# A change to a kernel

A Trainium2 kernel in Tile. Each change is traced through the code before it is run; then its result is given, and at the end why.

## The inputs

The reference program's inputs, by name, type and shape:

~~~text
x: float32 [128, 128, 256]
adj: int32 [128, 128, 128]
L0_gnn_W: float32 [256, 256]
L0_gnn_a_src: float32 [4, 64]
L0_gnn_a_dst: float32 [4, 64]
L1_gnn_weight: float32 [3, 256, 256]
L1_gnn_w_ih: float32 [768, 256]
L1_gnn_w_hh: float32 [768, 256]
L1_gnn_b_ih: float32 [768]
L1_gnn_b_hh: float32 [768]
L2_gnn_adj: float32 [1]
L2_gnn_weight: float32 [4, 256, 256]
L2_gnn_bias: float32 [256]
L3_gnn_W: float32 [256, 256]
L3_gnn_a: float32 [1, 512]
~~~

## The kernel

This version passes the check below.

~~~python
from contextlib import ExitStack
import concourse.bass as bass
import concourse.tile as tile
from concourse import mybir
from concourse.bass import ts
from concourse.masks import make_identity
from concourse._compat import with_exitstack
F32 = mybir.dt.float32
BF16 = mybir.dt.bfloat16
I32 = mybir.dt.int32
AF = mybir.ActivationFunctionType
ALU = mybir.AluOpType
AX = mybir.AxisListType
P = 128
N = 128
D = 256
C = D // P
H, F = 4, 64
L = 3
R = 4
G = 4
EPS = 1e-5
SLOPE = 0.2
NEG = -1e30
@with_exitstack
def kernel_body(ctx: ExitStack, tc: tile.TileContext, a: dict, out: bass.AP):
    nc = tc.nc
    x, adj = a["x"], a["adj"]
    B = x.shape[0]
    NG = B // G
    cp = ctx.enter_context(tc.tile_pool(name="const", bufs=1))
    sp = ctx.enter_context(tc.tile_pool(name="work", bufs=1))
    pp = ctx.enter_context(tc.tile_pool(name="psum", bufs=4, space=bass.MemoryType.PSUM))
    def bank(*shape, tag="ps"):
        t = pp.tile([P, 512], F32, tag=tag, name=tag)
        n = 1
        for s in shape:
            n *= s
        if len(shape) == 1:
            return t[:, :n]
        names = "abcd"[: len(shape)]
        sizes = {k: s for k, s in zip(names[1:], shape[1:])}
        return t[:, :n].rearrange(f"p ({' '.join(names)}) -> p {' '.join(names)}", **sizes)
    def matmul(ps, lhsT, rhs, start=True, stop=True):
        nc.tensor.matmul(ps, lhsT, rhs, start=start, stop=stop)
    def transpose(ps, src):
        nc.tensor.transpose(ps, src, ident)
    ident = cp.tile([P, P], F32, tag="ident", name="ident")
    make_identity(nc, ident)
    neghalf = cp.tile([P, G], F32, tag="neghalf", name="neghalf")
    nc.gpsimd.memset(neghalf, -0.5)
    negone = cp.tile([P, 1], F32, tag="negone", name="negone")
    nc.gpsimd.memset(negone, -1.0)
    unmet = cp.tile([P, NG], F32, tag="unmet", name="unmet")
    def load_inputs(g, graphs=None):
        graphs = slice(g * G, (g + 1) * G) if graphs is None else graphs
        xt = sp.tile([P, G, D], F32, tag="x0", name=f"x0_{g}", bufs=2)
        at = sp.tile([P, G, N], I32, tag="adj", name=f"adj_{g}", bufs=4)
        nc.sync.dma_start(xt, x[graphs].rearrange("g n d -> n g d"))
        nc.sync.dma_start(at, adj[graphs].rearrange("g n m -> n g m"))
        return xt, at
    w0 = cp.tile([P, C, D + 2 * H], F32, tag="w0", name="w0")
    nc.sync.dma_start(w0[:, :, :D], a["L0_gnn_W"].rearrange("(c p) o -> p c o", p=P))
    vec = sp.tile([P, 4, D], F32, tag="elu", name="vec", bufs=2)
    nc.sync.dma_start(vec[:, 0, :], a["L0_gnn_a_src"].rearrange("h f -> (h f)").partition_broadcast(P))
    nc.sync.dma_start(vec[:, 1, :], a["L0_gnn_a_dst"].rearrange("h f -> (h f)").partition_broadcast(P))
    nc.sync.dma_start(vec[:, 2, :], a["L3_gnn_a"][0, :D].partition_broadcast(P))
    nc.sync.dma_start(vec[:, 3, :], a["L3_gnn_a"][0, D:].partition_broadcast(P))
    queued = {0: load_inputs(0)}
    w1 = []
    for l, tag in enumerate(("hr", "xb", "x3T")):
        w1.append(sp.tile([P, C, D], F32, tag=tag, name=f"w1_{l}"))
        nc.scalar.dma_start(w1[l], a["L1_gnn_weight"][l].rearrange("(c p) o -> p c o", p=P))
    wih = []
    for e, tag in enumerate(("wh3", "x3")):
        wih.append(sp.tile([P, 3 * D], F32, tag=tag, name=f"wih_{e}"))
        nc.scalar.dma_start(wih[e], a["L1_gnn_w_ih"][e * P : (e + 1) * P, :])
    whh = cp.tile([P, C, 3 * D], F32, tag="whh", name="whh")
    nc.scalar.dma_start(whh, a["L1_gnn_w_hh"].rearrange("(c p) o -> p c o", p=P))
    bih = cp.tile([P, 3 * C], F32, tag="bih", name="bih")
    nc.scalar.dma_start(bih, a["L1_gnn_b_ih"])
    bhh = cp.tile([P, 3 * C], F32, tag="bhh", name="bhh")
    nc.scalar.dma_start(bhh, a["L1_gnn_b_hh"])
    w2 = cp.tile([P, R, C, D], F32, tag="w2", name="w2")
    nc.scalar.dma_start(w2, a["L2_gnn_weight"].rearrange("r (c p) o -> p r c o", p=P))
    b2 = cp.tile([P, D], F32, tag="b2", name="b2")
    nc.scalar.dma_start(b2, a["L2_gnn_bias"].partition_broadcast(P))
    w3 = cp.tile([P, C, D + 2], F32, tag="w3", name="w3")
    nc.scalar.dma_start(w3[:, :, :D], a["L3_gnn_W"].rearrange("(c p) o -> p c o", p=P))
    for c in range(C):
        for i in range(4):
            w, nh = (w0, H) if i < 2 else (w3, 1)
            prod = sp.tile([P, D], F32, tag="n", name=f"prod_{c}_{i}", bufs=2)
            nc.vector.tensor_mul(prod, w[:, c, :D], vec[:, i, :])
            lo = D + i % 2 * nh
            nc.vector.tensor_reduce(w[:, c, lo : lo + nh], prod.rearrange("p (h f) -> p h f", h=nh), AX.X, ALU.add)
    identb = cp.tile([P, P], BF16, tag="identb", name="identb")
    nc.vector.tensor_copy(identb, ident)
    picks = {}
    for S in (G * H, G):
        one = sp.tile([3 * S, S], F32, tag="pick", name=f"one_{S}", bufs=2)
        nc.vector.tensor_add(one, ident[: 3 * S, :S], ident[: 3 * S, S : 2 * S])
        nc.vector.tensor_add(one, one, ident[: 3 * S, 2 * S : 3 * S])
        picks[S] = cp.tile([3 * S, S, P], BF16, tag=f"pick{S}", name=f"pick_{S}")
        nc.vector.tensor_copy(picks[S], one.unsqueeze(2).to_broadcast([3 * S, S, P]))
    bhalf = cp.tile([P, 2 * C], F32, tag="bhalf", name="bhalf")
    nc.vector.tensor_add(bhalf, bih[:, : 2 * C], bhh[:, : 2 * C])
    nc.vector.tensor_scalar(bhalf, bhalf, 0.5, None, ALU.mult)
    bhn = cp.tile([P, C], F32, tag="bhn", name="bhn")
    nc.vector.tensor_scalar(bhn, bhh[:, 2 * C :], 0.5, None, ALU.mult)
    wc = cp.tile([P, L, C, 3 * D], F32, tag="wc", name="wc")
    def fold_weights():
        for l in range(L):
            w1T = sp.tile([P, C, D], F32, tag="agT", name=f"w1T_{l}", bufs=4)
            for e in range(C):
                ps = bank(C, P)
                for c in range(C):
                    transpose(ps[:, c, :], w1[l][:, c, ts(e, P)])
                nc.scalar.copy(w1T[:, e, :].rearrange("p (c d) -> p c d", c=C), ps)
            for c in range(C):
                for lo, hi in ((0, 512), (512, 3 * D)):
                    ps = bank(hi - lo)
                    for e in range(C):
                        matmul(ps, w1T[:, e, ts(c, P)], wih[e][:, lo:hi], start=e == 0, stop=e == C - 1)
                    nc.vector.tensor_copy(wc[:, l, c, lo:hi], ps)
    def transposed(src, tag, name, bufs=1):
        t = sp.tile([P, C, G * N], F32, tag=tag, name=name, bufs=bufs)
        for c in range(C):
            ps = bank(G, N)
            for g in range(G):
                transpose(ps[:, g, :], src[:, g, ts(c, P)])
            nc.scalar.copy(t[:, c, :].rearrange("p (g n) -> p g n", g=G), ps)
        return t
    def layernorm(y, tag, name, bufs=1):
        st = sp.tile([P, G, 6], F32, tag="st", name=f"st_{name}", bufs=2)
        mv = sp.tile([P, G, 2], F32, tag="mv", name=f"mv_{name}", bufs=2)
        rs = sp.tile([P, G], F32, tag="rs", name=f"rs_{name}", bufs=2)
        mr = sp.tile([P, G], F32, tag="mr", name=f"mr_{name}", bufs=2)
        o = sp.tile([P, G, D], F32, tag=tag, name=name, bufs=bufs)
        for g in range(G):
            nc.vector.bn_stats(st[:, g, :], y[:, g, :])
        for g in range(G):
            nc.vector.bn_aggr(mv[:, g, :], st[:, g, :])
        nc.vector.tensor_scalar(rs, mv[:, :, 1], EPS, None, ALU.add)
        nc.gpsimd.tensor_tensor(rs, rs, neghalf, ALU.pow)
        nc.vector.scalar_tensor_tensor(mr, mv[:, :, 0], -1.0, rs, ALU.mult, ALU.mult)
        for g in range(G):
            nc.scalar.activation(
                o[:, g, :], y[:, g, :], AF.Identity, bias=mr[:, g : g + 1], scale=rs[:, g : g + 1]
            )
        return o
    def residual_elu(h, xin, name):
        t = sp.tile([P, G, D], F32, tag="elu", name=f"elu_{name}", bufs=2)
        for k in range(0, G, 2):
            s = slice(k, k + 2)
            nc.vector.tensor_scalar(t[:, s], h[:, s], 0.0, None, ALU.min)
            nc.scalar.activation(t[:, s], t[:, s], AF.Exp)
            nc.vector.scalar_tensor_tensor(t[:, s], h[:, s], 0.0, t[:, s], ALU.max, ALU.add)
            nc.vector.scalar_tensor_tensor(h[:, s], t[:, s], -1.0, xin[:, s], ALU.add, ALU.add)
        return h
    def softmax_unscaled(em, nm, den, cols):
        nc.vector.scalar_tensor_tensor(em, em, SLOPE, em, ALU.mult, ALU.max)
        nc.vector.tensor_reduce(nm[:, cols], em, AX.X, ALU.max, negate=True)
        for r, i in enumerate(range(cols.start, cols.stop)):
            nc.scalar.activation(
                em[:, r, :], em[:, r, :], AF.Exp, bias=nm[:, i : i + 1], accum_out=den[:, i : i + 1]
            )
    def split(cols, name):
        g, h = cols.shape[1], cols.shape[2]
        t = sp.tile([P, 3, g, h], BF16, tag="split", name=f"split_{name}", bufs=2)
        r = sp.tile([P, g, h], F32, tag="rest", name=f"rest_{name}", bufs=2)
        nc.vector.tensor_copy(t[:, 0], cols)
        nc.vector.tensor_sub(r, cols, t[:, 0])
        nc.vector.tensor_copy(t[:, 1], r)
        nc.vector.tensor_sub(t[:, 2], r, t[:, 1])
        return t.rearrange("p k g h -> p (k g h)")
    def as_rows(cols, name):
        k = cols.shape[1]
        ps = pp.tile([P, 1024], BF16, tag="ps", name="psb")[:k, :N]
        nc.tensor.transpose(ps, cols, identb)
        rows = sp.tile([k, N], BF16, tag="rows", name=f"rows_{name}", bufs=2)
        nc.scalar.copy(rows, ps)
        return rows
    def absent(adj_t, name):
        nbias = sp.tile([P, G, N], F32, tag="nbias", name=f"nbias_{name}", bufs=2)
        nc.vector.tensor_scalar(nbias, adj_t, 0.0, NEG, ALU.is_le, ALU.mult)
        return nbias
    def head(st, inputs):
        g0 = st["g"]
        x0, adj_t = inputs()
        st["adj"] = adj_t
        if st["relations"] < R:
            above = sp.tile([P, G, N], F32, tag="adj_f", name=f"above_{g0}")
            nc.scalar.activation(above, adj_t, AF.Relu, bias=negone, accum_out=unmet[:, g0 : g0 + 1])
        nbias = absent(adj_t, f"0_{g0}")
        xT = transposed(x0, "x0T", f"x0T_{g0}")
        wh = sp.tile([P, G, D + 2 * H], F32, tag="wh0", name=f"wh0_{g0}")
        for g in range(G):
            ps = bank(D + 2 * H)
            for c in range(C):
                matmul(ps, xT[:, c, ts(g, N)], w0[:, c, :], start=c == 0, stop=c == C - 1)
            nc.scalar.copy(wh[:, g, :], ps)
        parts = split(wh[:, :, D + H :], f"0_{g0}")
        yield
        rows = as_rows(parts, f"0_{g0}")
        em = sp.tile([P, G, H, N], F32, tag="em", name=f"em0_{g0}")
        nm = sp.tile([P, G * H], F32, tag="nm", name=f"nm0_{g0}", bufs=2)
        den = sp.tile([P, G * H], F32, tag="den", name=f"den0_{g0}", bufs=2)
        for g in range(G):
            ps = bank(H, N)
            for h in range(H):
                matmul(ps[:, h, :], picks[G * H][:, g * H + h, :], rows)
            for h in range(H):
                nc.vector.scalar_tensor_tensor(
                    em[:, g, h, :], ps[:, h, :], wh[:, g, D + h : D + h + 1], nbias[:, g, :], ALU.add, ALU.add
                )
            softmax_unscaled(em[:, g], nm, den, slice(g * H, (g + 1) * H))
        yield
        y = sp.tile([P, G, D], F32, tag="y", name=f"y0_{g0}", bufs=3)
        for k in range(0, G, 2):
            aTs = []
            for g in range(k, k + 2):
                ps = bank(H, N)
                for h in range(H):
                    transpose(ps[:, h, :], em[:, g, h, :])
                aT = sp.tile([P, H, N], F32, tag="aT", name=f"aT0_{g0}_{g}", bufs=3)
                nc.vector.tensor_copy(aT, ps)
                aTs.append(aT)
            cols = slice(k * H, (k + 2) * H)
            nc.vector.reciprocal(den[:, cols], den[:, cols])
            ps = bank(2, H, F)
            for i, aT in enumerate(aTs):
                for h in range(H):
                    matmul(ps[:, i, h, :], aT[:, h, :], wh[:, k + i, ts(h, F)])
            nc.vector.tensor_tensor(
                y[:, k : k + 2, :].rearrange("p g (h f) -> p (g h) f", h=H),
                ps.rearrange("p g h f -> p (g h) f"),
                den[:, cols].unsqueeze(2).to_broadcast([P, 2 * H, F]),
                ALU.mult,
            )
            if k + 2 < G:
                yield
        residual_elu(y, x0, f"0_{g0}")
        st["x1"] = layernorm(y, "x1", f"x1_{g0}", bufs=2)
        edge = sp.tile([P, G, N], F32, tag="edge", name=f"edge_{g0}", bufs=2)
        nc.vector.tensor_scalar(edge, adj_t, 0.0, None, ALU.not_equal)
        st["edge"] = edge
        yield
    def neighbours(src, edge, c, name):
        agT = sp.tile([P, G * N], F32, tag="agT", name=name, bufs=4)
        ps = bank(G, N)
        for g in range(G):
            matmul(ps[:, g, :], src[:, g, :], edge[:, g, :])
        nc.vector.tensor_copy(agT, ps.rearrange("p g n -> p (g n)"))
        return agT
    def body(st):
        g0, x1, edge = st["g"], st["x1"], st["edge"]
        hT = transposed(x1, "hT", f"h0T_{g0}", bufs=3)
        agT = [neighbours(x1[:, :, ts(c, P)], edge, c, f"agT0{c}_{g0}") for c in range(C)]
        for l in range(L):
            last = l == L - 1
            hn = sp.tile([P, C, G * N], F32, tag="hT", name=f"h{l + 1}T_{g0}", bufs=3)
            ag_next = []
            def turn(c, hn=hn, ag_next=ag_next, l=l):
                ps = bank(G, N)
                for g in range(G):
                    transpose(ps[:, g, :], hn[:, c, ts(g, N)])
                hN = sp.tile([P, G, N], F32, tag="hN", name=f"h{l + 1}N{c}_{g0}", bufs=3)
                nc.scalar.copy(hN, ps)
                ag_next.append(neighbours(hN, edge, c, f"agT{l + 1}{c}_{g0}"))
            for c in range(C):
                parts = (
                    (0, (whh, wc[:, l])),
                    (1, (whh, wc[:, l])),
                    (2, (whh,)),
                    (2, (wc[:, l],)),
                )
                gates = [bank(G * N, tag="gate") for _ in parts]
                halves = ((0,), (1,)) if c == 0 else ((0, 1),)
                for ks in halves:
                    for ps, (sel, ws) in zip(gates, parts):
                        for k in ks:
                            for w in ws:
                                s = hT[:, k, :] if w is whh else agT[k]
                                matmul(
                                    ps, w[:, k, ts(sel * C + c, P)], s,
                                    start=k == 0 and w is ws[0], stop=k == C - 1 and w is ws[-1],
                                )
                    if len(ks) == 1 and ks[0] == 0 and l > 0:
                        yield
                        turn_last(1)
                rz = sp.tile([P, 2, G * N], F32, tag="rz", name=f"rz{l}{c}_{g0}", bufs=2)
                for sel in range(2):
                    b = bhalf[:, sel * C + c : sel * C + c + 1]
                    nc.scalar.activation(rz[:, sel, :], gates[sel], AF.Tanh, bias=b, scale=0.5)
                n = sp.tile([P, G * N], F32, tag="n", name=f"n{l}{c}_{g0}", bufs=2)
                nc.scalar.activation(n, gates[2], AF.Identity, bias=bhn[:, c : c + 1], scale=0.5)
                nc.vector.scalar_tensor_tensor(n, rz[:, 0, :], 1.0, n, ALU.add, ALU.mult)
                nc.vector.tensor_add(n, n, gates[3])
                nc.scalar.activation(n, n, AF.Tanh, bias=bih[:, 2 * C + c : 2 * C + c + 1])
                d = sp.tile([P, G * N], F32, tag="d", name=f"d{l}{c}_{g0}", bufs=2)
                nc.gpsimd.tensor_sub(d, hT[:, c, :], n)
                nc.vector.scalar_tensor_tensor(d, rz[:, 1, :], 1.0, d, ALU.add, ALU.mult)
                nc.vector.scalar_tensor_tensor(hn[:, c, :], d, 0.5, n, ALU.mult, ALU.add)
                if c == 0:
                    yield
            if not last:
                turn(0)
            turn_last = turn
            hT, agT = hn, ag_next
        st["h"] = hT
        yield
    def tail(st):
        g0, x1, hT, adj_t, relations = st["g"], st["x1"], st["h"], st["adj"], st["relations"]
        y = sp.tile([P, G, D], F32, tag="y", name=f"y1_{g0}", bufs=3)
        for c in range(C):
            ps = bank(G, N)
            for g in range(G):
                transpose(ps[:, g, :], hT[:, c, ts(g, N)])
            nc.vector.tensor_add(y[:, :, ts(c, P)], ps, x1[:, :, ts(c, P)])
        adj_f = sp.tile([P, G, N], F32, tag="adj_f", name=f"adj_f_{g0}")
        nc.gpsimd.tensor_copy(adj_f, adj_t)
        x2 = layernorm(y, "x2", f"x2_{g0}")
        xb = sp.tile([P, G, D], F32, tag="xb", name=f"xb_{g0}")
        for g in range(G):
            nc.gpsimd.tensor_add(xb[:, g, :], x2[:, g, :], b2)
        yield
        rel = sp.tile([P, G, relations, N], F32, tag="em3" if relations == 1 else "em", name=f"rel_{g0}", bufs=2 if relations == 1 else 1)
        ps = bank(G, N)
        for g in range(G):
            transpose(ps[:, g, :], adj_f[:, g, :])
        for r in range(relations):
            nc.vector.tensor_scalar(rel[:, :, r, :], ps, float(r + 1), None, ALU.is_equal)
        y = sp.tile([P, G, D], F32, tag="y", name=f"y2_{g0}", bufs=3)
        step = G // relations
        for k in range(0, G, step):
            hr = sp.tile([P, C, step, relations, N], F32, tag="hr", name=f"hr_{g0}_{k}")
            for c in range(C):
                ps = bank(step, relations, N)
                for g in range(k, k + step):
                    matmul(ps[:, g - k], x2[:, g, ts(c, P)], rel[:, g, :relations, :])
                nc.scalar.copy(hr[:, c], ps)
            if k + step == G:
                yield
            for pair in range(k, k + step, 2):
                graphs = range(pair, min(pair + 2, k + step))
                ps = bank(len(graphs), D)
                for i in graphs:
                    for r in range(relations):
                        for c in range(C):
                            matmul(
                                ps[:, i - pair, :],
                                hr[:, c, i - k, r, :],
                                w2[:, r, c, :],
                                start=r == 0 and c == 0,
                                stop=r == relations - 1 and c == C - 1,
                            )
                s = slice(graphs.start, graphs.stop)
                nc.vector.tensor_add(y[:, s, :], ps, xb[:, s, :])
        x3 = layernorm(y, "x3", f"x3_{g0}")
        nbias = absent(adj_t, f"3_{g0}")
        yield
        xT = transposed(x3, "x3T", f"x3T_{g0}")
        wh = sp.tile([P, G, D + 2], F32, tag="wh3", name=f"wh3_{g0}")
        for g in range(G):
            ps = bank(D + 2)
            for c in range(C):
                matmul(ps, xT[:, c, ts(g, N)], w3[:, c, :], start=c == 0, stop=c == C - 1)
            nc.scalar.copy(wh[:, g, :], ps)
        parts = split(wh[:, :, D + 1 :], f"3_{g0}")
        yield
        rows = as_rows(parts, f"3_{g0}")
        em = sp.tile([P, G, N], F32, tag="em3", name=f"em3_{g0}", bufs=2)
        nm = sp.tile([P, G], F32, tag="nm", name=f"nm3_{g0}", bufs=2)
        den = sp.tile([P, G], F32, tag="den", name=f"den3_{g0}", bufs=2)
        ps = bank(G, N)
        for g in range(G):
            matmul(ps[:, g, :], picks[G][:, g, :], rows)
        for g in range(G):
            nc.vector.scalar_tensor_tensor(
                em[:, g, :], ps[:, g, :], wh[:, g, D : D + 1], nbias[:, g, :], ALU.add, ALU.add
            )
        softmax_unscaled(em, nm, den, slice(0, G))
        nc.vector.reciprocal(den, den)
        yield
        aT = sp.tile([P, G, N], F32, tag="aT", name=f"aT3_{g0}", bufs=3)
        ps = bank(G, N)
        for g in range(G):
            transpose(ps[:, g, :], em[:, g, :])
        nc.scalar.copy(aT, ps)
        yield
        y = sp.tile([P, G, D], F32, tag="y", name=f"y3_{g0}", bufs=3)
        for k in range(0, G, 2):
            ps = bank(2, D)
            for g in range(k, k + 2):
                matmul(ps[:, g - k, :], aT[:, g, :], wh[:, g, :D])
            nc.vector.tensor_tensor(
                y[:, k : k + 2, :], ps, den[:, k : k + 2].unsqueeze(2).to_broadcast([P, 2, D]), ALU.mult
            )
        residual_elu(y, x3, f"3_{g0}")
        o = layernorm(y, "o", f"o_{g0}", bufs=2)
        st["store"](o)
        yield
    PERIOD = "bethbehbetbhthbbt"
    def start(g0):
        st = {"g": g0, "relations": 1}
        def inputs():
            got = queued.pop(g0)
            if g0 + 1 < NG:
                queued[g0 + 1] = load_inputs(g0 + 1)
            return got
        def store(o):
            nc.sync.dma_start(out[g0 * G : (g0 + 1) * G].rearrange("g n d -> n g d"), o)
        st["store"] = store
        return st, head(st, inputs)
    def step(gen):
        if gen is not None:
            next(gen, None)
    st, h = start(0)
    step(h)
    step(h)
    fold_weights()
    for _ in h:
        pass
    states = {0: st}
    t = e = None
    for p in range(NG + 2):
        b = body(states[p]) if p < NG else None
        e, t = t, tail(states.pop(p - 1)) if 0 < p <= NG else None
        h = None
        if p + 1 < NG:
            states[p + 1], h = start(p + 1)
        for which in PERIOD:
            step({"b": b, "h": h, "t": t, "e": e}[which])
    total = sp.tile([P, 1], F32, tag="total", name="total")
    nc.vector.tensor_reduce(total, unmet, AX.X, ALU.add)
    ones = sp.tile([P, 1], F32, tag="ones", name="ones")
    nc.vector.memset(ones, 1.0)
    ps = bank(1)
    matmul(ps[:1, :], total, ones)
    again = sp.tile([1, 1], I32, tag="again", name="again")
    nc.vector.tensor_scalar(again, ps[:1, :], 0.0, None, ALU.is_gt)
    redo = nc.values_load(again[:1, :1], min_val=0, max_val=1)
    with tc.If(redo > 0):
        with tc.For_i(0, B, G) as first:
            def inputs():
                return load_inputs("all", bass.ds(first, G))
            def store(o):
                nc.sync.dma_start(out[bass.ds(first, G)].rearrange("g n d -> n g d"), o)
            st = {"g": "all", "relations": R, "store": store}
            for stage in (lambda: head(st, inputs), lambda: body(st), lambda: tail(st)):
                for _ in stage():
                    pass
_INS = [
    "x", "adj", "L0_gnn_W", "L0_gnn_a_src", "L0_gnn_a_dst", "L1_gnn_weight", "L1_gnn_w_ih", "L1_gnn_w_hh",
    "L1_gnn_b_ih", "L1_gnn_b_hh", "L2_gnn_weight", "L2_gnn_bias", "L3_gnn_W", "L3_gnn_a",
]
_OUT = ((128, 128, 256), "float32")
def kernel(**inputs):
    import numpy as _np
    import concourse.bacc as _bacc
    import concourse.tile as _tile
    from concourse import mybir as _mybir
    from concourse.bass_utils import run_bass_kernel_spmd as _run
    laid = {name: _np.asarray(inputs[name]) for name in _INS}
    for name in ("L1_gnn_w_ih", "L1_gnn_w_hh", "L3_gnn_W"):
        laid[name] = laid[name].T
    for name in ("L1_gnn_b_ih", "L1_gnn_b_hh"):
        laid[name] = laid[name].reshape(-1, P).T
    nc = _bacc.Bacc("TRN2", target_bir_lowering=False, num_devices=1)
    arrays, args = {}, {}
    for name in _INS:
        v = _np.ascontiguousarray(laid[name])
        arrays[f"in_{name}_dram"] = v
        args[name] = nc.dram_tensor(
            f"in_{name}_dram", v.shape, _mybir.dt.from_np(v.dtype), kind="ExternalInput"
        ).ap()
    shape, dtype = _OUT
    out = nc.dram_tensor("out_0_dram", shape, _mybir.dt.from_np(_np.dtype(dtype)), kind="ExternalOutput").ap()
    with _tile.TileContext(nc) as tc:
        kernel_body(tc, args, out)
    r = _run(nc, [arrays], core_ids=[0])
    return r.results[0]["out_0_dram"]
~~~

## The check

Each version is built for the chip and then run in the instruction-level simulator with its race detector on. The run must end, and the outputs must be finite and agree with the reference within bounds. A version can fail by a data race, a semaphore race, a deadlock, NaN or inf, wrong values, a read of memory that it has not written, or a refusal by the build. The simulator fills memory that was never written with NaN and refuses most reads of bytes that still belong to an earlier tile. Tile gives a tile its slot at its first write; tiles of one tag take their slots in the order in which the code first writes them, while other ready work may be reordered; a deadlock over slots is found when the kernel is built. The race detector takes semaphore waits and drains, with what follows from them, as order. Queue order serves between TensorE's matmuls and transposes, except in the row-tile case below; on another engine it does not order a compute instruction's write after an earlier compute instruction's read, whatever the distance. It also counts as data races, when nothing orders them, two engines on one PSUM bank and 32-partition quadrant, reads included; two matmuls from different row tiles of one tiling mode into one bank and quadrant; and two Pool instructions in which different Q7 cores both read or both write the same 16 partitions, the cores being counted from each operand's start partition. A wait on an engine's compute instruction covers its earlier compute instructions. Most reads of SBUF or PSUM bytes last written under another tensor's name are refused, padding included.

## Change 1, to the kernel above

~~~diff
--- before.py
+++ after.py
@@ -18,6 +18,7 @@
 H, F = 4, 64
 L = 3
 R = 4
+Q = 32
 G = 4
 EPS = 1e-5
 SLOPE = 0.2
@@ -30,6 +31,7 @@
     NG = B // G
     cp = ctx.enter_context(tc.tile_pool(name="const", bufs=1))
     sp = ctx.enter_context(tc.tile_pool(name="work", bufs=1))
+    dp = ctx.enter_context(tc.tile_pool(name="scratch", bufs=2, space=bass.MemoryType.DRAM))
     pp = ctx.enter_context(tc.tile_pool(name="psum", bufs=4, space=bass.MemoryType.PSUM))
     def bank(*shape, tag="ps"):
         t = pp.tile([P, 512], F32, tag=tag, name=tag)
@@ -52,21 +54,44 @@
     negone = cp.tile([P, 1], F32, tag="negone", name="negone")
     nc.gpsimd.memset(negone, -1.0)
     unmet = cp.tile([P, NG], F32, tag="unmet", name="unmet")
-    def load_inputs(g, graphs=None):
-        graphs = slice(g * G, (g + 1) * G) if graphs is None else graphs
-        xt = sp.tile([P, G, D], F32, tag="x0", name=f"x0_{g}", bufs=2)
+    def squares(t, src):
+        for b in range(P // Q):
+            nc.sync.dma_start(
+                t[ts(b, Q)].rearrange("r (i s) -> r i s", s=Q),
+                src.rearrange("(i r) m -> r i m", r=Q)[:, :, ts(b, Q)],
+            )
+    def turned_squares(src, name):
+        a, b = src.shape[1], src.shape[2]
+        d = dp.tile([a * b * P, P], F32, tag="turn", name=f"d_{name}", bufs=4)
+        nc.sync.dma_start(d.rearrange("(a b p) m -> p a b m", a=a, b=b), src)
+        t = sp.tile([P, a * b * P], F32, tag="sq", name=f"sq_{name}", bufs=3)
+        squares(t, d)
+        return t
+    def load_adj(g, graphs):
         at = sp.tile([P, G, N], I32, tag="adj", name=f"adj_{g}", bufs=4)
+        nc.sync.dma_start(at, adj[graphs].rearrange("g n m -> n g m"))
+        return at
+    def load_rows(g, graphs):
+        xt = sp.tile([P, G, D], F32, tag="x0", name=f"x0_{g}")
         nc.sync.dma_start(xt, x[graphs].rearrange("g n d -> n g d"))
-        nc.sync.dma_start(at, adj[graphs].rearrange("g n m -> n g m"))
-        return xt, at
+        return xt
+    def load_x_squares(g, graphs):
+        t = sp.tile([P, C, G * N], F32, tag="sq", name=f"sq_x0_{g}", bufs=3)
+        for c in range(C):
+            squares(t[:, c, :], x[graphs].rearrange("g n d -> (g n) d")[:, ts(c, P)])
+        return t
+    def load_adj_squares(g, graphs):
+        t = sp.tile([P, G * N], I32, tag="adj_s", name=f"adj_s_{g}")
+        squares(t, adj[graphs].rearrange("g n m -> (g n) m"))
+        return t
+    queued = {0: (load_adj(0, slice(0, G)), load_x_squares(0, slice(0, G)))}
     w0 = cp.tile([P, C, D + 2 * H], F32, tag="w0", name="w0")
     nc.sync.dma_start(w0[:, :, :D], a["L0_gnn_W"].rearrange("(c p) o -> p c o", p=P))
-    vec = sp.tile([P, 4, D], F32, tag="elu", name="vec", bufs=2)
+    vec = sp.tile([P, 4, D], F32, tag="y", name="vec", bufs=3)
     nc.sync.dma_start(vec[:, 0, :], a["L0_gnn_a_src"].rearrange("h f -> (h f)").partition_broadcast(P))
     nc.sync.dma_start(vec[:, 1, :], a["L0_gnn_a_dst"].rearrange("h f -> (h f)").partition_broadcast(P))
     nc.sync.dma_start(vec[:, 2, :], a["L3_gnn_a"][0, :D].partition_broadcast(P))
     nc.sync.dma_start(vec[:, 3, :], a["L3_gnn_a"][0, D:].partition_broadcast(P))
-    queued = {0: load_inputs(0)}
     w1 = []
     for l, tag in enumerate(("hr", "xb", "x3T")):
         w1.append(sp.tile([P, C, D], F32, tag=tag, name=f"w1_{l}"))
@@ -81,8 +106,11 @@
     nc.scalar.dma_start(bih, a["L1_gnn_b_ih"])
     bhh = cp.tile([P, 3 * C], F32, tag="bhh", name="bhh")
     nc.scalar.dma_start(bhh, a["L1_gnn_b_hh"])
-    w2 = cp.tile([P, R, C, D], F32, tag="w2", name="w2")
-    nc.scalar.dma_start(w2, a["L2_gnn_weight"].rearrange("r (c p) o -> p r c o", p=P))
+    w2 = cp.tile([P, C, D], F32, tag="w2", name="w2")
+    def load_w2(t, r):
+        nc.scalar.dma_start(t, a["L2_gnn_weight"][r].rearrange("(c p) o -> p c o", p=P))
+        return t
+    load_w2(w2, 0)
     b2 = cp.tile([P, D], F32, tag="b2", name="b2")
     nc.scalar.dma_start(b2, a["L2_gnn_bias"].partition_broadcast(P))
     w3 = cp.tile([P, C, D + 2], F32, tag="w3", name="w3")
@@ -123,13 +151,9 @@
                     for e in range(C):
                         matmul(ps, w1T[:, e, ts(c, P)], wih[e][:, lo:hi], start=e == 0, stop=e == C - 1)
                     nc.vector.tensor_copy(wc[:, l, c, lo:hi], ps)
-    def transposed(src, tag, name, bufs=1):
+    def transposed(squares, tag, name, bufs=1):
         t = sp.tile([P, C, G * N], F32, tag=tag, name=name, bufs=bufs)
-        for c in range(C):
-            ps = bank(G, N)
-            for g in range(G):
-                transpose(ps[:, g, :], src[:, g, ts(c, P)])
-            nc.scalar.copy(t[:, c, :].rearrange("p (g n) -> p g n", g=G), ps)
+        nc.vector.transpose(t.rearrange("p c m -> p (c m)"), squares)
         return t
     def layernorm(y, tag, name, bufs=1):
         st = sp.tile([P, G, 6], F32, tag="st", name=f"st_{name}", bufs=2)
@@ -150,13 +174,13 @@
             )
         return o
     def residual_elu(h, xin, name):
-        t = sp.tile([P, G, D], F32, tag="elu", name=f"elu_{name}", bufs=2)
         for k in range(0, G, 2):
             s = slice(k, k + 2)
-            nc.vector.tensor_scalar(t[:, s], h[:, s], 0.0, None, ALU.min)
-            nc.scalar.activation(t[:, s], t[:, s], AF.Exp)
-            nc.vector.scalar_tensor_tensor(t[:, s], h[:, s], 0.0, t[:, s], ALU.max, ALU.add)
-            nc.vector.scalar_tensor_tensor(h[:, s], t[:, s], -1.0, xin[:, s], ALU.add, ALU.add)
+            t = sp.tile([P, 2, D], F32, tag="elu", name=f"elu_{name}_{k}", bufs=3)
+            nc.vector.tensor_scalar(t, h[:, s], 0.0, None, ALU.min)
+            nc.scalar.activation(t, t, AF.Exp)
+            nc.vector.scalar_tensor_tensor(t, h[:, s], 0.0, t, ALU.max, ALU.add)
+            nc.vector.scalar_tensor_tensor(h[:, s], t, -1.0, xin[:, s], ALU.add, ALU.add)
         return h
     def softmax_unscaled(em, nm, den, cols):
         nc.vector.scalar_tensor_tensor(em, em, SLOPE, em, ALU.mult, ALU.max)
@@ -186,14 +210,14 @@
         nc.vector.tensor_scalar(nbias, adj_t, 0.0, NEG, ALU.is_le, ALU.mult)
         return nbias
     def head(st, inputs):
-        g0 = st["g"]
-        x0, adj_t = inputs()
+        g0, graphs = st["g"], st["graphs"]
+        adj_t, x0s = inputs()
         st["adj"] = adj_t
+        xT = transposed(x0s.rearrange("p c m -> p (c m)"), "x0T", f"x0T_{g0}")
         if st["relations"] < R:
-            above = sp.tile([P, G, N], F32, tag="adj_f", name=f"above_{g0}")
+            above = sp.tile([P, G, N], F32, tag="adj_T", name=f"above_{g0}")
             nc.scalar.activation(above, adj_t, AF.Relu, bias=negone, accum_out=unmet[:, g0 : g0 + 1])
         nbias = absent(adj_t, f"0_{g0}")
-        xT = transposed(x0, "x0T", f"x0T_{g0}")
         wh = sp.tile([P, G, D + 2 * H], F32, tag="wh0", name=f"wh0_{g0}")
         for g in range(G):
             ps = bank(D + 2 * H)
@@ -203,35 +227,33 @@
         parts = split(wh[:, :, D + H :], f"0_{g0}")
         yield
         rows = as_rows(parts, f"0_{g0}")
-        em = sp.tile([P, G, H, N], F32, tag="em", name=f"em0_{g0}")
         nm = sp.tile([P, G * H], F32, tag="nm", name=f"nm0_{g0}", bufs=2)
         den = sp.tile([P, G * H], F32, tag="den", name=f"den0_{g0}", bufs=2)
-        for g in range(G):
-            ps = bank(H, N)
-            for h in range(H):
-                matmul(ps[:, h, :], picks[G * H][:, g * H + h, :], rows)
-            for h in range(H):
-                nc.vector.scalar_tensor_tensor(
-                    em[:, g, h, :], ps[:, h, :], wh[:, g, D + h : D + h + 1], nbias[:, g, :], ALU.add, ALU.add
-                )
-            softmax_unscaled(em[:, g], nm, den, slice(g * H, (g + 1) * H))
-        yield
-        y = sp.tile([P, G, D], F32, tag="y", name=f"y0_{g0}", bufs=3)
+        ems = []
         for k in range(0, G, 2):
-            aTs = []
+            em = sp.tile([P, 2, H, N], F32, tag="em", name=f"em0_{g0}_{k}", bufs=2)
             for g in range(k, k + 2):
                 ps = bank(H, N)
                 for h in range(H):
-                    transpose(ps[:, h, :], em[:, g, h, :])
-                aT = sp.tile([P, H, N], F32, tag="aT", name=f"aT0_{g0}_{g}", bufs=3)
-                nc.vector.tensor_copy(aT, ps)
-                aTs.append(aT)
+                    matmul(ps[:, h, :], picks[G * H][:, g * H + h, :], rows)
+                for h in range(H):
+                    nc.vector.scalar_tensor_tensor(
+                        em[:, g - k, h, :], ps[:, h, :], wh[:, g, D + h : D + h + 1], nbias[:, g, :], ALU.add, ALU.add
+                    )
+                softmax_unscaled(em[:, g - k], nm, den, slice(g * H, (g + 1) * H))
+            ems.append(turned_squares(em, f"em0_{g0}_{k}"))
+        x0 = load_rows(g0, graphs)
+        yield
+        y = sp.tile([P, G, D], F32, tag="y", name=f"y0_{g0}", bufs=3)
+        for k in range(0, G, 2):
+            aT = sp.tile([P, 2, H, N], F32, tag="aT", name=f"aT0_{g0}_{k}", bufs=2)
+            nc.vector.transpose(aT.rearrange("p g h n -> p (g h n)"), ems[k // 2])
             cols = slice(k * H, (k + 2) * H)
             nc.vector.reciprocal(den[:, cols], den[:, cols])
             ps = bank(2, H, F)
-            for i, aT in enumerate(aTs):
+            for i in range(2):
                 for h in range(H):
-                    matmul(ps[:, i, h, :], aT[:, h, :], wh[:, k + i, ts(h, F)])
+                    matmul(ps[:, i, h, :], aT[:, i, h, :], wh[:, k + i, ts(h, F)])
             nc.vector.tensor_tensor(
                 y[:, k : k + 2, :].rearrange("p g (h f) -> p (g h) f", h=H),
                 ps.rearrange("p g h f -> p (g h) f"),
@@ -242,6 +264,7 @@
                 yield
         residual_elu(y, x0, f"0_{g0}")
         st["x1"] = layernorm(y, "x1", f"x1_{g0}", bufs=2)
+        st["x1s"] = turned_squares(st["x1"].rearrange("p g (c m) -> p c g m", c=C), f"x1_{g0}")
         edge = sp.tile([P, G, N], F32, tag="edge", name=f"edge_{g0}", bufs=2)
         nc.vector.tensor_scalar(edge, adj_t, 0.0, None, ALU.not_equal)
         st["edge"] = edge
@@ -255,7 +278,7 @@
         return agT
     def body(st):
         g0, x1, edge = st["g"], st["x1"], st["edge"]
-        hT = transposed(x1, "hT", f"h0T_{g0}", bufs=3)
+        hT = transposed(st["x1s"], "hT", f"h0T_{g0}", bufs=3)
         agT = [neighbours(x1[:, :, ts(c, P)], edge, c, f"agT0{c}_{g0}") for c in range(C)]
         for l in range(L):
             last = l == L - 1
@@ -265,7 +288,7 @@
                 ps = bank(G, N)
                 for g in range(G):
                     transpose(ps[:, g, :], hn[:, c, ts(g, N)])
-                hN = sp.tile([P, G, N], F32, tag="hN", name=f"h{l + 1}N{c}_{g0}", bufs=3)
+                hN = sp.tile([P, G, N], F32, tag="hN", name=f"h{l + 1}N{c}_{g0}", bufs=2)
                 nc.scalar.copy(hN, ps)
                 ag_next.append(neighbours(hN, edge, c, f"agT{l + 1}{c}_{g0}"))
             for c in range(C):
@@ -276,17 +299,17 @@
                     (2, (wc[:, l],)),
                 )
                 gates = [bank(G * N, tag="gate") for _ in parts]
-                halves = ((0,), (1,)) if c == 0 else ((0, 1),)
-                for ks in halves:
+                order = [(k, w) for k in range(C) for w in (whh, wc[:, l])]
+                cuts = (order[:2], order[2:3], order[3:]) if c == 0 else (order,)
+                for some in cuts:
                     for ps, (sel, ws) in zip(gates, parts):
-                        for k in ks:
-                            for w in ws:
+                        for k, w in some:
+                            if (w is whh and ws[0] is whh) or (w is not whh and ws[-1] is not whh):
+                                first = k == 0 and (w is whh) == (ws[0] is whh)
+                                final = k == C - 1 and (w is whh) == (ws[-1] is whh)
                                 s = hT[:, k, :] if w is whh else agT[k]
-                                matmul(
-                                    ps, w[:, k, ts(sel * C + c, P)], s,
-                                    start=k == 0 and w is ws[0], stop=k == C - 1 and w is ws[-1],
-                                )
-                    if len(ks) == 1 and ks[0] == 0 and l > 0:
+                                matmul(ps, w[:, k, ts(sel * C + c, P)], s, start=first, stop=final)
+                    if some is cuts[0] and c == 0 and l > 0:
                         yield
                         turn_last(1)
                 rz = sp.tile([P, 2, G * N], F32, tag="rz", name=f"rz{l}{c}_{g0}", bufs=2)
@@ -312,33 +335,31 @@
         yield
     def tail(st):
         g0, x1, hT, adj_t, relations = st["g"], st["x1"], st["h"], st["adj"], st["relations"]
+        h3s = turned_squares(hT.rearrange("p c (g n) -> p c g n", g=G), f"h3_{g0}")
+        adj_s = load_adj_squares(g0, st["graphs"])
+        h3 = sp.tile([P, C, G, P], F32, tag="x2", name=f"h3_{g0}")
+        nc.vector.transpose(h3.rearrange("p c g m -> p (c g m)"), h3s)
         y = sp.tile([P, G, D], F32, tag="y", name=f"y1_{g0}", bufs=3)
-        for c in range(C):
-            ps = bank(G, N)
-            for g in range(G):
-                transpose(ps[:, g, :], hT[:, c, ts(g, N)])
-            nc.vector.tensor_add(y[:, :, ts(c, P)], ps, x1[:, :, ts(c, P)])
-        adj_f = sp.tile([P, G, N], F32, tag="adj_f", name=f"adj_f_{g0}")
-        nc.gpsimd.tensor_copy(adj_f, adj_t)
+        rows_of = "p g (c m) -> p g c m"
+        nc.gpsimd.tensor_add(y.rearrange(rows_of, c=C), h3.rearrange("p c g m -> p g c m"), x1.rearrange(rows_of, c=C))
         x2 = layernorm(y, "x2", f"x2_{g0}")
         xb = sp.tile([P, G, D], F32, tag="xb", name=f"xb_{g0}")
         for g in range(G):
             nc.gpsimd.tensor_add(xb[:, g, :], x2[:, g, :], b2)
         yield
-        rel = sp.tile([P, G, relations, N], F32, tag="em3" if relations == 1 else "em", name=f"rel_{g0}", bufs=2 if relations == 1 else 1)
-        ps = bank(G, N)
-        for g in range(G):
-            transpose(ps[:, g, :], adj_f[:, g, :])
-        for r in range(relations):
-            nc.vector.tensor_scalar(rel[:, :, r, :], ps, float(r + 1), None, ALU.is_equal)
+        adj_T = sp.tile([P, G, N], I32, tag="adj_T", name=f"adj_T_{g0}")
+        nc.vector.transpose(adj_T.rearrange("p g n -> p (g n)"), adj_s)
         y = sp.tile([P, G, D], F32, tag="y", name=f"y2_{g0}", bufs=3)
         step = G // relations
         for k in range(0, G, step):
+            rel = sp.tile([P, step, relations, N], F32, tag="rel", name=f"rel_{g0}_{k}")
+            for r in range(relations):
+                nc.vector.tensor_scalar(rel[:, :, r, :], adj_T[:, k : k + step, :], float(r + 1), None, ALU.is_equal)
             hr = sp.tile([P, C, step, relations, N], F32, tag="hr", name=f"hr_{g0}_{k}")
             for c in range(C):
                 ps = bank(step, relations, N)
                 for g in range(k, k + step):
-                    matmul(ps[:, g - k], x2[:, g, ts(c, P)], rel[:, g, :relations, :])
+                    matmul(ps[:, g - k], x2[:, g, ts(c, P)], rel[:, g - k])
                 nc.scalar.copy(hr[:, c], ps)
             if k + step == G:
                 yield
@@ -347,20 +368,22 @@
                 ps = bank(len(graphs), D)
                 for i in graphs:
                     for r in range(relations):
+                        w = w2 if r == 0 else load_w2(sp.tile([P, C, D], F32, tag="w2r", name=f"w2r_{r}_{i}"), r)
                         for c in range(C):
                             matmul(
                                 ps[:, i - pair, :],
                                 hr[:, c, i - k, r, :],
-                                w2[:, r, c, :],
+                                w[:, c, :],
                                 start=r == 0 and c == 0,
                                 stop=r == relations - 1 and c == C - 1,
                             )
                 s = slice(graphs.start, graphs.stop)
                 nc.vector.tensor_add(y[:, s, :], ps, xb[:, s, :])
         x3 = layernorm(y, "x3", f"x3_{g0}")
+        x3s = turned_squares(x3.rearrange("p g (c m) -> p c g m", c=C), f"x3_{g0}")
         nbias = absent(adj_t, f"3_{g0}")
         yield
-        xT = transposed(x3, "x3T", f"x3T_{g0}")
+        xT = transposed(x3s, "x3T", f"x3T_{g0}")
         wh = sp.tile([P, G, D + 2], F32, tag="wh3", name=f"wh3_{g0}")
         for g in range(G):
             ps = bank(D + 2)
@@ -370,7 +393,7 @@
         parts = split(wh[:, :, D + 1 :], f"3_{g0}")
         yield
         rows = as_rows(parts, f"3_{g0}")
-        em = sp.tile([P, G, N], F32, tag="em3", name=f"em3_{g0}", bufs=2)
+        em = sp.tile([P, G, N], F32, tag="em3", name=f"em3_{g0}")
         nm = sp.tile([P, G], F32, tag="nm", name=f"nm3_{g0}", bufs=2)
         den = sp.tile([P, G], F32, tag="den", name=f"den3_{g0}", bufs=2)
         ps = bank(G, N)
@@ -383,7 +406,7 @@
         softmax_unscaled(em, nm, den, slice(0, G))
         nc.vector.reciprocal(den, den)
         yield
-        aT = sp.tile([P, G, N], F32, tag="aT", name=f"aT3_{g0}", bufs=3)
+        aT = sp.tile([P, G, N], F32, tag="aT3", name=f"aT3_{g0}")
         ps = bank(G, N)
         for g in range(G):
             transpose(ps[:, g, :], em[:, g, :])
@@ -398,40 +421,44 @@
                 y[:, k : k + 2, :], ps, den[:, k : k + 2].unsqueeze(2).to_broadcast([P, 2, D]), ALU.mult
             )
         residual_elu(y, x3, f"3_{g0}")
-        o = layernorm(y, "o", f"o_{g0}", bufs=2)
+        o = layernorm(y, "o", f"o_{g0}")
         st["store"](o)
         yield
-    PERIOD = "bethbehbetbhthbbt"
+    PERIOD = "btebabtatbeebhbth"
     def start(g0):
-        st = {"g": g0, "relations": 1}
+        st = {"g": g0, "graphs": slice(g0 * G, (g0 + 1) * G), "relations": 1}
         def inputs():
             got = queued.pop(g0)
             if g0 + 1 < NG:
-                queued[g0 + 1] = load_inputs(g0 + 1)
+                graphs = slice((g0 + 1) * G, (g0 + 2) * G)
+                queued[g0 + 1] = (load_adj(g0 + 1, graphs), load_x_squares(g0 + 1, graphs))
             return got
         def store(o):
-            nc.sync.dma_start(out[g0 * G : (g0 + 1) * G].rearrange("g n d -> n g d"), o)
+            nc.sync.dma_start(out[st["graphs"]].rearrange("g n d -> n g d"), o)
         st["store"] = store
         return st, head(st, inputs)
     def step(gen):
         if gen is not None:
             next(gen, None)
-    st, h = start(0)
-    step(h)
-    step(h)
+    states, heads = {}, {}
+    states[0], heads[0] = start(0)
+    step(heads[0])
+    step(heads[0])
     fold_weights()
-    for _ in h:
+    states[1], heads[1] = start(1)
+    step(heads[1])
+    for _ in heads.pop(0):
         pass
-    states = {0: st}
-    t = e = None
+    step(heads[1])
+    t = None
     for p in range(NG + 2):
         b = body(states[p]) if p < NG else None
         e, t = t, tail(states.pop(p - 1)) if 0 < p <= NG else None
-        h = None
-        if p + 1 < NG:
-            states[p + 1], h = start(p + 1)
+        if p + 2 < NG:
+            states[p + 2], heads[p + 2] = start(p + 2)
+        turns = {"b": b, "h": heads.get(p + 2), "a": heads.pop(p + 1, None), "t": t, "e": e}
         for which in PERIOD:
-            step({"b": b, "h": h, "t": t, "e": e}[which])
+            step(turns[which])
     total = sp.tile([P, 1], F32, tag="total", name="total")
     nc.vector.tensor_reduce(total, unmet, AX.X, ALU.add)
     ones = sp.tile([P, 1], F32, tag="ones", name="ones")
@@ -443,11 +470,12 @@
     redo = nc.values_load(again[:1, :1], min_val=0, max_val=1)
     with tc.If(redo > 0):
         with tc.For_i(0, B, G) as first:
+            graphs = bass.ds(first, G)
             def inputs():
-                return load_inputs("all", bass.ds(first, G))
+                return load_adj("all", graphs), load_x_squares("all", graphs)
             def store(o):
-                nc.sync.dma_start(out[bass.ds(first, G)].rearrange("g n d -> n g d"), o)
-            st = {"g": "all", "relations": R, "store": store}
+                nc.sync.dma_start(out[graphs].rearrange("g n d -> n g d"), o)
+            st = {"g": "all", "graphs": graphs, "relations": R, "store": store}
             for stage in (lambda: head(st, inputs), lambda: body(st), lambda: tail(st)):
                 for _ in stage():
                     pass
~~~

### Trace

1. The diff, in order.
- `Q = 32` and a DRAM pool `scratch` are added.
- `load_inputs` is replaced by `squares`, `turned_squares` (tag `turn`, 4 buffers; tag `sq`, 3), `load_adj`, `load_rows` (`x0`, now 1), `load_x_squares` and `load_adj_squares` (`adj_s`, 1). `queued` holds adj and x squares. `vec` moves to tag `y`.
- `w2` shrinks to relation 0, with tag `w2r` for the others.
- `transposed` becomes one VectorE 32×32 transpose. `residual_elu` uses half tiles, `elu` with 3 buffers.
- The head uses `em` ×2 and `aT` ×2, loads x0 late, and makes x1 squares. `above` moves to `adj_T`.
- The body takes `x1s`, `hN` ×2, and three matmul cuts.
- The tail takes h3 squares in tag `x2`, a Pool add for y, `adj_T`, `rel` per chunk, x3 squares, `em3` ×1, `aT3`, and `o` ×1.
- `PERIOD` changes, and the prologue interleaves heads 0 and 1. The redo loop carries `graphs`.

2. Does the blocked transpose give a full one? `squares` writes t[32b+r, 32i+s] = src[32i+r, 32b+s]. The Trainium skill's VectorE page says the engine transposes 32×32 blocks independently. The result is out[32b+s, 32i+r] = src[32i+r, 32b+s], which is the full transpose. For x, `(g n)` gives i from 0 to 15 with N=128, so the columns are g*128+n, as `xT[:, c, ts(g, N)]` reads them. For em, (a b p) gives 1024 columns in g, h, n order. The values are right.

3. Are the new operands legal? The SBUF side of each DMA has partitions in dim 0 and runs of 32 elements inside the row. The h3 add, `nc.gpsimd.tensor_add(y..., h3..., x1...)`, touches only SBUF. `adj_T` is I32 from I32 `adj_s`, both 512 wide. The comparison reads it as SBUF. Nothing illegal is seen.

4. Does SBUF hold it? Constants: ident 512, w0 2112, whh 6144, w2 2048, b2 1024, w3 2064, identb 256, picks 5120, wc 18432, unmet 128 and about 224 of small tiles, so about 38064 bytes. Work: y 12288, x0 4096, adj 8192, sq 12288, adj_s 2048, hr, xb, x3T, x3, x0T, x2 and o 28672, wh3 4128, n 4096, agT 8192, x1 8192, elu 6144, em3 2048, nbias 4096, adj_T 2048, wh0 4224, em 8192, aT 8192, aT3 2048, edge 4096, hT 12288, hN 4096, rz 8192, d 4096, rel 2048, w2r 2048, and about 1700 small, so about 167750. The total is near 205800, under about 208 KiB, with about 7 KiB spare. PSUM has `ps` 4 and `gate` 4, which is 8 banks.

5. Do the generator counts match? `PERIOD` holds b 6, t 4, e 3, a 2, h 2. The body yields 1 + 2 + 2 + 1 = 6. The tail yields 7, which is 4 + 3. The head yields 4, which is 2 + 2. `st["h"]` is set before the sixth body yield. The counts agree.

6. Matmul cuts: `order` is (0,whh), (0,wc), (1,whh), (1,wc). For the r and z gates, start falls on (0,whh) and stop on (1,wc). For `(whh,)` only whh entries pass, and for `(wc[:, l],)` only the others, provided that the identity test against whh is true for that object, which it is. `turn_last(1)` supplies agT[1] before the third cut, and (1,whh) needs only hT[:,1]. This closes.

7. The prologue runs: head 0 stages 1 and 2, `fold_weights()`, head 1 stage 1, head 0 stages 3 and 4, head 1 stage 2. Which single-buffer tiles cross? First `sq`: x0_0, x0_1, em0_0, em0_2, then x0_2 on head 1's `inputs()`. x0_0 is released by its transpose, and x0_1, em0_0 and em0_2 fill three slots. x0_2 waits, but the transpose of x0_1 into x0T_1 needs only x0T_0 released, which its four groups of matmuls did. That transpose is ready and frees a slot. No cycle comes from `sq`.

8. Next `wh0`: `wh = sp.tile([P, G, D + 2 * H], F32, tag="wh0", ...)` has no bufs, and the pool has `bufs=1`. wh0_0 is last read in head 0 stages 3 and 4 by `matmul(ps[:, i, h, :], aT[:, i, h, :], wh[:, k + i, ts(h, F)])`. wh0_1 is first written in head 1 stage 1 by `nc.scalar.copy(wh[:, g, :], ps)`, which the code places before those reads. So the first copy waits for stages 3 and 4 of head 0. Alone this could be reordered away, since those stages do not read wh0_1.

9. Can head 0 stages 3 and 4 really go ahead? They need a `ps` tile: `ps = bank(2, H, F)`. Tag `ps` has 4 slots, first written in code order. Head 1 stage 1 takes four before it: g = 0, 1, 2, 3, each `bank(D + 2 * H)`. Their matmuls read xT_1 and w0, which are ready, so all four slots fill. Each is released only by its copy into wh0_1. Copy g=0 is the first write of wh0_1 and has no slot; the other three write the same tile. Stage 3's ps is the fifth tile and cannot be placed.

10. Is any link escapable? Banks used earlier by head 0 and the folding are released, but the tag still has only 4. `gate` is a separate tag and `bank(2, H, F)` uses the default "ps". Order within the tag prevents stage 3's bank from overtaking. The cycle is: wh0_1 copy → release of wh0_0 → stage 3 matmul → fifth `ps` → release of a head 1 `ps` → wh0_1 copy. It holds on every schedule.

11. Steady state for comparison: within a period a3 and a4 of head p+1 come before h1 of head p+2, so wh0 is released in code order there. In the passing code one head ended before the next began. Only the prologue reverses the order.

12. Remaining places: x0 is loaded in stage 2 and head 1's stage 2 follows head 0's residual, so one buffer serves. den and nm have two buffers, and within a period the e-step softmax precedes its uses in the same stage or next. DRAM scratch round trips use whole tile names that Tile tracks.

13. Weighing: no wrong value or illegal operand was found, and space closes by about 7 KiB. The slot cycle of steps 8 to 10 is certain and would be found while the build schedules the prologue, before any simulation. The forecast is a deadlock over `wh0` and the four `ps` banks.

Verdict before the run: it deadlocks (chance of passing: 4 in 100).

### Result

The version deadlocked.

~~~text
DeadlockException: Deadlock detected!
Tile x0_1_545 (needed by I-546, InstDMACopy from kernel.py::76) is waiting for a slot of tag 'x0' of pool 'work' (bufs=1); all of that tag's slots are held by x0_0_280.
Tile edge_2_1233 (needed by I-1234, InstTensorScalarPtr from kernel.py::269) is waiting for a slot of tag 'edge' of pool 'work' (bufs=2); all of that tag's slots are held by edge_0_461, edge_1_741.
Tile nbias_3_0_1274 (needed by I-1275, InstTensorScalarPtr from kernel.py::210) is waiting for a slot of tag 'nbias' of pool 'work' (bufs=2); all of that tag's slots are held by nbias_0_1_372, nbias_0_2_843.
Tile wh0_1_374 (needed by I-378, InstTensorCopy from kernel.py::226) is waiting for a slot of tag 'wh0' of pool 'work' (bufs=1); all of that tag's slots are held by wh0_0_175.
Tile ps_401 (needed by I-402, InstMatmult from kernel.py::47) is waiting for a slot of tag 'ps' (without tag= or offset=, a tile's tag is its name) of pool 'psum' (bufs=4); all of that tag's slots are held by ps_375, ps_379, ps_383, ps_387.
Tile adj_4_1361 (needed by I-1362, InstDMACopy from kernel.py::72) is waiting for a slot of tag 'adj' of pool 'work' (bufs=4); all of that tag's slots are held by adj_0_76, adj_1_158, adj_2_357, adj_3_828.
Tile rel_1_0_1749 (needed by I-1750, InstTensorScalarPtr from kernel.py::357) is waiting for a slot of tag 'rel' of pool 'work' (bufs=1); all of that tag's slots are held by rel_0_0_1168.
Tile adj_s_3_2846 (needed by I-2847, InstDMACopy from kernel.py::59) is waiting for a slot of tag 'adj_s' of pool 'work' (bufs=1); all of that tag's slots are held by adj_s_2_2218.
If the tiles on a line above must be live at the same time, raise bufs= for their tag or give some of them another tag.
  line 508, in kernel: with _tile.TileContext(nc) as tc:
~~~

## Trying a fix

Steps 8 to 10 found it: `wh0_1_374` waits for `wh0_0_175`, while `ps_375`, `ps_379`, `ps_383` and `ps_387` block `ps_401`. Head 0 must finish before head 1's stage 1 is coded, which keeps `wh0` at one buffer.

~~~diff
--- before.py
+++ after.py
@@ -446,8 +446,8 @@
     step(heads[0])
     fold_weights()
+    for _ in heads.pop(0):
+        pass
     states[1], heads[1] = start(1)
     step(heads[1])
-    for _ in heads.pop(0):
-        pass
     step(heads[1])
     t = None
~~~

The last reads of `wh0_0` now precede the four banks and the copies of head 1, as in the steady loop. No space is added. Risks remain: `sq` fills its three slots, but ready transposes free one each time. `x3`, with one buffer, is written at the ninth turn before its predecessor's last read at the twelfth; those later stages need nothing from it, so reordering should resolve that. Numbers and operands have not run yet. Chance of passing: 77 in 100.

The patched version was refused by the build.

~~~text
ValueError: Unable to balance aps with more than 3 dims for APs d_x1_all_20532 and x1_all_20516 with shapes [128, 8, 1, 128] and [128, 2, 4, 128]; aps [[128, 128], [16384, 8], [1, 1], [1, 128]] and [[1024, 128], [128, 2], [256, 4], [1, 128]]
  Generated at kernel.py:66
  line 508, in kernel: with _tile.TileContext(nc) as tc:
~~~

### A second try, on top of the first

The run shows the deadlock gone; a fault that it hid now shows. The message names `d_x1_all_20532`, `x1_all_20516` and kernel.py:66, the DMA in `turned_squares` that writes `d`. The view `"p g (c m) -> p c g m"` gives the tile steps 128 over 2 chunks and 256 over 4 graphs. These two dims cannot merge, because 4 × 256 is not 128. The DRAM side merges to 8 blocks of step 16384, but the tile side keeps four dims, 128 by 2 by 4 by 128, where the message allows three. Change 1 added that single transfer of `src`. `x3` is passed with the same view; `em` and `hT` are contiguous over both dims. A repair must give each DMA at most three dims on both sides. One DMA per index of `a`, inside the helper, mends `x1` and `x3` together and leaves the layout of `d` alone.

~~~diff
--- before.py
+++ after.py
@@ -64,5 +64,6 @@
         a, b = src.shape[1], src.shape[2]
         d = dp.tile([a * b * P, P], F32, tag="turn", name=f"d_{name}", bufs=4)
-        nc.sync.dma_start(d.rearrange("(a b p) m -> p a b m", a=a, b=b), src)
+        for i in range(a):
+            nc.sync.dma_start(d.rearrange("(a b p) m -> p a b m", a=a, b=b)[:, i], src[:, i])
         t = sp.tile([P, a * b * P], F32, tag="sq", name=f"sq_{name}", bufs=3)
         squares(t, d)
~~~

Each transfer is now partition, 4 blocks and 128 elements on both sides, so it needs three dims. Both writes cover all of `d`, and the reads in `squares` wait for both; tiles, slots and bytes stay the same. The DMAs in `squares` have 32 rows, the blocks and 32 elements, also three dims. What remains is a later refusal, for instance of the VectorE transposes, or a fault in simulation, since no version of this change has run yet. Chance of passing: 77 in 100.

The patched version passed the check.

The patched version, which was not run on a chip, passed the build and the check with one transfer per index of `a`. That cures the dim refusal for the check. The reordered prologue, in place in both runs, cures the slot cycle but gives up the written interleaving of head 1's first stage with head 0's end. A second `wh0` buffer, 4224 bytes more, is another place to mend, untested. The patch of the second try never ran without that of the first.

## Why change 1 failed

The deciding rule for the deadlock, that tiles of one tag get their slots in the order in which the code first writes them, is part of the check's terms. Before the change one head was written to its end before the next one's first stage, so a blocked write could not hold the banks which the last readers needed. The message's other six lines are likely consequences: x0_1, for one, waits for x0_0, which head 0's residual reads.

The build stopped the first patched version by a second rule, which its message states: neither side of a DMA may keep more than three dims once the two are balanced. Before the change x1 and x3 were transposed on TensorE one `src[:, g, ts(c, P)]` at a time, so no DMA had to carry chunk and graph as separate dims.

On a chip. The build stops while the instructions are being ordered, so no program exists and nothing reaches a chip.

The trace in hindsight. The forecast was right, and steps 8 to 10 decided it. Step 3 lists what each DMA's SBUF side must satisfy but does not count dims over both sides. So it and step 13 missed the transfer of x1 and x3 in `turned_squares`, which the build refused once the deadlock was gone.

Step 12 is false where it says that the softmax of e "precedes its uses in the same stage or next": only the reciprocal of `den` is in that stage, and the multiply comes two stages later. The two buffers still suffice by code order. Three smaller statements are also inexact, without effect on the forecast. In step 1 the tile in tag `x2` is the transposed h3, while its squares are in `sq`. In step 3 not every DMA has runs of 32 elements: the store to scratch in `turned_squares` has runs of 128. Step 7 lists `sq` under single-buffer tiles, but it has three buffers.

No `sq` line appears in the deadlock message, in keeping with step 7. The patched version ran and passed, which bears out the values of steps 2 and 6 for the inputs of the check, and the generator counts of step 5.

To carry over. When the stages of successive items are interleaved in a software pipeline or its prologue, list for each tag whether the code places a tile's first write before the last use of each of the tiles that hold all of that tag's slots. Then count the PSUM banks that the blocked writes leave full and ask whether such a last use needs another bank of the same tag. For each new DMA, merge the dims on both sides and count those that remain on each.
